# A change to a kernel

A Trainium2 kernel in Tile. Each change is traced through the code before it is run; then its result is given, and at the end why.

## The inputs

From the reference program:

~~~python
kernel_name = 'mk_macaron_d4_jaxref_r8_8adc66'
~~~

The reference program's inputs, by name, type and shape:

~~~text
L0_attn_x: float32 [4, 512, 128]
L0_attn_w_qkv: float32 [384, 128]
L0_attn_w_out: float32 [128, 128]
L0_attn_rel_emb: float32 [129, 8]
L0_ffn_input_patterns: float32 [1024, 128]
L0_ffn_process_input_weights: float32 [512, 1024]
L0_ffn_process_values: float32 [512, 64]
L0_ffn_output_input_weights: float32 [1024, 64]
L0_ffn_output_patterns: float32 [1024, 128]
L1_attn_Wq: float32 [128, 128]
L1_attn_Wk: float32 [128, 128]
L1_attn_Wv: float32 [128, 128]
L1_attn_Wo: float32 [128, 128]
L1_attn_Wb: float32 [128, 16]
L1_attn_bb: float32 [16]
L1_ffn_in_proj_w: float32 [384, 128]
L1_ffn_in_proj_b: float32 [384]
L1_ffn_out_proj_w: float32 [128, 128]
L1_ffn_out_proj_b: float32 [128]
L1_ffn_gate_w: float32 [8, 128]
L1_ffn_gate_b: float32 [8]
L1_ffn_expert_w: float32 [8, 128, 128]
L1_ffn_expert_b: float32 [8, 128]
L1_ffn_ln1_w: float32 [128]
L1_ffn_ln1_b: float32 [128]
L1_ffn_ln2_w: float32 [128]
L1_ffn_ln2_b: float32 [128]
L2_attn_Wqkv: float32 [384, 128]
L2_attn_Wout: float32 [128, 128]
L2_ffn_router_w: float32 [128, 8]
L2_ffn_router_b: float32 [8]
L2_ffn_w1: float32 [8, 128, 1024]
L2_ffn_b1: float32 [8, 1024]
L2_ffn_w2: float32 [8, 512, 128]
L2_ffn_b2: float32 [8, 128]
L3_attn_Wq: float32 [128, 128]
L3_attn_bq: float32 [128]
L3_attn_Wk: float32 [128, 128]
L3_attn_bk: float32 [128]
L3_attn_Wv: float32 [128, 128]
L3_attn_bv: float32 [128]
L3_attn_Wo: float32 [128, 128]
L3_attn_bo: float32 [128]
L3_ffn_wqkv: float32 [2, 128, 1536]
L3_ffn_q_scale: float32 [2, 64]
L3_ffn_k_scale: float32 [2, 64]
L3_ffn_wo: float32 [2, 512, 128]
L3_ffn_ln_g: float32 [2, 128]
L3_ffn_ln_b: float32 [2, 128]
L3_ffn_w1: float32 [2, 128, 682]
L3_ffn_b1: float32 [2, 682]
L3_ffn_w2: float32 [2, 341, 128]
L3_ffn_b2: float32 [2, 128]
~~~

## The kernel

This version passes the check below. Parts that the changes do not touch are left out, as marked.

~~~python
import math
from collections import deque
from contextlib import contextmanager
import numpy as np
import concourse.bass as bass
import concourse.tile as tile
from concourse import mybir
from concourse._compat import with_exitstack
from concourse.bass import ts
from concourse.masks import make_identity
F32, I32 = mybir.dt.float32, mybir.dt.int32
AF = mybir.ActivationFunctionType
ALU = mybir.AluOpType
AX = mybir.AxisListType
P = 128
B, S, D, H, HD = 4, 512, 128, 16, 8
NT = B * S // P
TB = S // P
NEG = -1.0e30
BIG = 3.0e38
GONE = -3.0e38
SC8 = 1.0 / math.sqrt(HD)
HID = int(D * 4 * 2 / 3)
HCH = [(0, 128), (128, 128), (256, HID - 256)]
KI, KP, KO = 128, 64, 128
SLOTS = NT + 7
class Columns:
    def __init__(self, blocks):
        self.at, self.n = {}, 0
        for name, width in blocks:
            self.at[name] = (self.n, self.n + width)
            self.n += width
    def __call__(self, t, name):
        a, b = self.at[name]
        return t[:, a:b]
    def pack(self, parts):
        out = np.zeros((P, self.n), np.float32)
        for name, (a, b) in self.at.items():
            v = np.asarray(parts[name])
            v = v.reshape(v.shape[0], -1)
# ... lines 41 to 47 stand in the diff
W0 = Columns([
    ("ip", 1024), ("piw", 8 * 512), ("pv", 4 * 64), ("oiw", 1024), ("op", 8 * 128),
    ("wqkv", 384), ("wo", 128), ("E", 512),
])
WS = Columns([
    ("1a_w", 400), ("1a_wo", 128),
    ("1f_wq", 128), ("1f_wk", 128), ("1f_wv", 128), ("1f_wo", 128), ("1f_bq", 1), ("1f_bk", 1),
    ("gate", 8), ("ew", 1024), ("eb", 128),
    ("2a_q", 128), ("2a_qs", 128), ("2a_k", 128), ("2a_ks", 128), ("2a_v", 128), ("2a_o", 128),
    ("2f_rw", 8),
])
WS3 = Columns([
    ("3a_q", 128), ("3a_qs", 128), ("3a_k", 128), ("3a_ks", 128), ("3a_v", 128), ("3a_o", 128),
    ("3a_bq", 1), ("3a_bqs", 1), ("3a_bk", 1), ("3a_bks", 1),
])
W2F = Columns([("w1", 1024), ("w2", 4 * 128), ("b1", 8), ("b2", 128)])
W3 = Columns([
    (f"{n}{l}", w)
    for l in range(2)
    for n, w in (
        ("wq", 512), ("wk", 512), ("wv", 512), ("wo", 512), ("w1", 2 * HID), ("w2", 384), ("tab", TB * 256),
# ... lines 69 to 78 left out
def tile_macaron(ctx, tc, x_in, const_in, vec_in, w0_in, ws_in, ws3_in, w2f_in, w3_in, out):
# ... lines 80 to 82 left out
    dram = ctx.enter_context(pool("dram", space=bass.MemoryType.DRAM))
    psum = {}
    @contextmanager
    def banks(name, **bufs):
        with pool(name, space=bass.MemoryType.PSUM) as p:
            psum["pool"], psum["bufs"] = p, bufs or {"s": 4, "t": 2, "m": 2}
            yield
    def bank(tag, name):
        n = 2 if tag in "kqd" else 1
        return psum["pool"].tile([P, n * 512], F32, tag=tag, name=name, bufs=psum["bufs"][tag])
    x = keep.tile([P, NT, D], F32, name="x")
# ... lines 94 to 97 left out
    for a, b in ((W0.at["ip"][0], W0.at["ip"][1]), (W0.at["piw"][0], W0.at["op"][1]), (W0.at["wqkv"][0], W0.n)):
# ... lines 99 to 109 left out
    def const(name):
        return CONST(cst, name)
    CT, ST, causal, kmask, kmax = const("CT"), const("ST"), const("causal"), const("kmask"), const("kmax")
    y = keep.tile([P, NT, D], F32, name="y")
    yT = keep.tile([P, B, S], F32, name="yT")
    yTf = yT.rearrange("p b s -> p (b s)")
    last_evac = [0]
    def evac(dst, src):
        last_evac[0] ^= 1
        if last_evac[0]:
            nc.scalar.copy(dst, src)
        else:
            nc.vector.tensor_copy(dst, src)
    def mm(dst, lhsT, rhs, start=True, stop=True):
        nc.tensor.matmul(dst, lhsT=lhsT, rhs=rhs, start=start, stop=stop)
    def transpose(dst, src):
        return nc.tensor.transpose(dst, src, ident[: src.shape[0], : src.shape[0]])
    def mm_in_order(dst, lhsT, rhs, start=True, stop=True):
        tc.keep_in_program_order(nc.tensor.matmul(dst, lhsT=lhsT, rhs=rhs, start=start, stop=stop))
    def transpose_in_order(dst, src):
        tc.keep_in_program_order(transpose(dst, src))
    def bcast(ap, n):
        return ap[:, :, None].to_broadcast([ap.shape[0], ap.shape[1], n])
    def rows(ap, n):
        return ap[:, None, :].to_broadcast([ap.shape[0], n, ap.shape[1]])
    def inverse_root(sb, dst, src, name, op, c, eng=None):
        n = src.shape[-1]
# ... lines 137 to 139 left out
        eng.tensor_scalar(xx, src, c, None, op)
        eng.tensor_scalar(yy.bitcast(I32), xx.bitcast(I32), -0.5, float(0x5F3759DF), ALU.mult, ALU.add)
        for i in range(3):
            to = dst if i == 2 else yy
            eng.tensor_mul(t, yy, yy)
            if eng is nc.vector:
                eng.scalar_tensor_tensor(t, t, -0.5, xx, ALU.mult, ALU.mult)
                eng.scalar_tensor_tensor(to, t, 1.5, yy, ALU.add, ALU.mult)
# ... lines 148 to 171 left out
    def statistics(src, b, eng=None):
        st = keep.tile([P, TB, 6], F32, tag="ln_st", name="ln_st", bufs=2)
        mv = keep.tile([P, TB, 2], F32, tag="ln_mv", name="ln_mv", bufs=3)
        r = keep.tile([P, TB], F32, tag="ln_r", name="ln_r", bufs=3)
        for t in range(TB):
            nc.vector.bn_stats(st[:, t, :], src[:, b * TB + t, :])
            nc.vector.bn_aggr(mv[:, t, :], st[:, t, :])
        inverse_root(keep, r, mv[:, :, 1], "ir4", ALU.add, 1e-5, eng or nc.gpsimd)
        return mv, r
    def scaled(dst, src, b, stats):
        mv, r = stats
        for t in range(b * TB, b * TB + TB):
            i = t - b * TB
            nc.vector.tensor_scalar(dst[:, t, :], src[:, t, :], mv[:, i, 0:1], r[:, i : i + 1], ALU.subtract, ALU.mult)
    def normalize(dst, src, b, eng=None):
        scaled(dst, src, b, statistics(src, b, eng))
    def turn(b):
        pt = bank("m", "pt_y")
        for t in range(TB):
            transpose_in_order(pt[:, ts(t, P)], y[:, b * TB + t, :])
        nc.scalar.copy(yT[:, b, :], pt)
    clock, chains = [0], []
    def chain(b):
        parts = deque()
        chains.append([b, clock[0], parts])
        return lambda gap, f, products=True: parts.append((gap, f, products))
# ... lines 198 to 202 left out
    def tick(busy=False):
        clock[0] += 1
        for c in list(chains):
            while c[2] and clock[0] >= c[1] + c[2][0][0] and not (busy and c[2][0][2]):
                busy |= c[2][0][2]
                run(c)
    def leave_normed(b, spare, gap, eng=None):
        st = []
        spare(1, lambda: st.append(statistics(x, b, eng)), False)
        def scale():
            scaled(y, x, b, st[0])
            ready.add(b)
        spare(gap, scale, False)
        spare(gap, lambda: turn(b))
# ... lines 217 to 221 left out
    def take(b):
        finish_chains(b)
        if b in ready:
            ready.discard(b)
            return True
        return False
# ... lines 228 to 231 left out
    def begin(sb):
        finish_chains()
        if ready:
            for b in range(B):
                begin_sequence(b)
        else:
            layernorm(sb, y, x)
            to_yT()
    def project_out(sb, o, rec, wo):
        ao = sb.tile([P, D], F32, tag="ao", name="ao", bufs=2)
        if rec is None:
            nc.vector.tensor_copy(ao, o)
        else:
            nc.vector.tensor_mul(
                ao.rearrange("p (h d) -> p h d", d=HD), o.rearrange("p (h d) -> p h d", d=HD), bcast(rec, HD)
            )
        pt = bank("t", "pt_o")
        transpose(pt[:, :D], ao)
        aoT = sb.tile([P, P], F32, tag="aoT", name="aoT", bufs=2)
        nc.scalar.copy(aoT, pt[:, :D])
        po = bank("m", "po")
        mm(po[:, :D], aoT, wo)
        return po[:, :D]
    def softmax_heads(sb, s, n):
        m = s.shape[1]
        mx = sb.tile([P, m], F32, tag="sm_mx", name="sm_mx")
        nc.vector.tensor_reduce(mx, s, AX.X, ALU.max)
        nc.vector.tensor_sub(s, s, bcast(mx, n))
        nc.scalar.activation(s, s, AF.Exp, scale=SC8)
        sm = sb.tile([P, m], F32, tag="sm_sm", name="sm_sm", bufs=2)
        nc.vector.tensor_reduce(sm, s, AX.X, ALU.add)
        nc.vector.reciprocal(sm, sm)
        return sm
    def softmax8(sb, lg):
        r = sb.tile([P, lg.shape[1]], F32, tag="s8", name="s8")
        nc.vector.tensor_reduce(r, lg, AX.X, ALU.max)
        nc.vector.tensor_sub(lg, lg, bcast(r, 8))
        nc.scalar.activation(lg, lg, AF.Exp)
        nc.vector.tensor_reduce(r, lg, AX.X, ALU.add)
        nc.vector.reciprocal(r, r)
        nc.vector.tensor_mul(lg, lg, bcast(r, 8))
    def first_max(sb, g, name):
# ... lines 274 to 276 left out
        nc.vector.tensor_reduce(m, g, AX.X, ALU.max)
        nc.vector.tensor_tensor(oh, g, bcast(m, 8), ALU.is_equal)
        nc.vector.tensor_mul(oh, oh, rows(const("rev"), n))
        nc.vector.tensor_reduce(m, oh, AX.X, ALU.max)
        nc.vector.tensor_tensor(oh, oh, bcast(m, 8), ALU.is_equal)
        return oh
    def l0_ffn(tag):
        with pool(tag) as sb:
            begin(sb)
            acc = sb.tile([P, 8, B], F32, name="acc")
            ip = W0(w0, "ip")
            for c in range(8):
                for b in range(B):
                    pa = bank("s", "pa")
                    mm(pa, ip[:, ts(c, P)], yT[:, b, :])
# ... lines 292 to 314 left out
            for half in range(2):
                pt = bank("t", "pt_a")
                for c in range(4):
                    transpose(pt[:B, ts(c, P)], acc[:, half * 4 + c, :])
                nc.vector.tensor_scalar_mul(ra[:, ts(half, 512)], pt[:B, :], 1.0 / S)
            w, _ = top(ra, 1024, KI, "in")
# ... lines 321 to 323 left out
            for c in range(8):
                mm(pp[:B, :], reprT[:, c, :], piw[:, c, :], c == 0, c == 7)
# ... lines 326 to 331 left out
            nc.scalar.activation(ea, pa, AF.Exp, bias=nm)
            sm = sb.tile([B, 1], F32, name="sm")
            pw = masked(w, ea, 512, "pw", accum_out=sm)
            nc.vector.reciprocal(sm, sm)
            nc.vector.tensor_scalar_mul(pw, pw, sm)
            pwT = columns(pw, 4, "pwT")
            pg = bank("m", "pg")
            pv = W0(w0, "pv").rearrange("p (c n) -> p c n", n=64)
            for c in range(4):
                mm(pg[:64, :B], pv[:, c, :], pwT[:, c, :], c == 0, c == 3)
            agg = sb.tile([64, B], F32, name="agg")
            nc.vector.tensor_copy(agg, pg[:64, :B])
            oa = sb.tile([B, 1024], F32, tag="ra", name="oa")
            oiw = W0(w0, "oiw")
            for half in range(2):
                po = bank("m", "po0")
                mm(po[:B, :], agg, oiw[:64, ts(half, 512)])
                nc.scalar.activation(oa[:, ts(half, 512)], po[:B, :], AF.Gelu)
            w, _ = top(oa, 1024, KO, "out")
            oT = columns(masked(w, oa, 1024, "osel"), 8, "oT")
            po = bank("m", "po1")
            op = W0(w0, "op").rearrange("p (c n) -> p c n", n=D)
            for c in range(8):
                mm(po[:B, :D], oT[:, c, :], op[:, c, :], c == 0, c == 7)
            o4 = sb.tile([B, D], F32, name="o4")
            nc.vector.tensor_copy(o4, po[:B, :D])
            pb = bank("m", "pb")
            selb = const("selb")
            for b in range(B):
                mm(pb[:, ts(b, D)], selb[:B, ts(b, P)], o4)
            for b in range(B):
# ... lines 363 to 459 stand in the diff
            mj = kmask[:, j : j + 1]
            if j % 2:
                nc.scalar.activation(km[:, j, :], src, AF.Identity, scale=mj)
            else:
                nc.vector.tensor_scalar_mul(km[:, j, :], src, mj)
        return km
    LEAD = 5
    VW = HD + 1
    MIX = dict(k=1, q=2, o=1, m=1)
    def marked_keys(sb, src, bias):
        km = sb.tile([P, 4, S], F32, tag="km", name="km", bufs=2)
        for j in range(4):
            mj, bj = kmask[:, j : j + 1], bias[:, j : j + 1]
            if j % 2:
                nc.scalar.activation(km[:, j, :], src, AF.Identity, scale=mj, bias=bj)
            else:
                nc.vector.tensor_scalar(km[:, j, :], src, mj, bj, ALU.mult, ALU.add)
        return km
    def attention_tiles(sb):
        vh, nm = [], []
        for i in range(2):
            v = sb.tile([P, TB, H * VW + 32 - VW], F32, tag=f"vh{i}", name=f"vh{i}")
            nc.gpsimd.memset(v, 1.0)
            vh.append(v)
            n = sb.tile([P, TB, P], F32, tag=f"nm{i}", name=f"nm{i}")
            nc.gpsimd.memset(n, 0.0)
            nm.append(n)
        return vh, nm
    def values(vh, b, wv, bias):
        pv = bank("m", "pv")
        for t in range(TB):
            mm_in_order(pv[:, ts(t, D)], yT[:, b, ts(t, P)], wv)
        b3 = bass.AP(bias.tensor, bias.offset, [list(bias.ap[0]), [0, TB], [HD, H], [1, HD]])
        nc.vector.tensor_add(
            vh[:, :, : H * VW].rearrange("p t (h c) -> p t h c", c=VW)[:, :, :, :HD],
            pv.rearrange("p (t h d) -> p t h d", h=H, d=HD), b3,
        )
    def dense_attention(sb, prepare, finish, wo, masked):
# ... lines 498 to 502 left out
        def seq(b):
            if b not in seqs:
                seqs[b] = {"vh": vhs[b % 2], "ao": sb.tile([P, TB, D], F32, tag="ao", name="ao", bufs=2)}
            return seqs[b]
        def maxima(step, half):
            (b, j), qt = units[step // TB], order[step % TB]
            qT, km = seqs[b]["q"], seqs[b]["k"]
            nk = (qt + 1) * P if masked else S
            pq = bank("q", "pq_at")
            for i in range(2):
                g = half * 2 + i
                mm_in_order(
                    pq[:, i * 512 : i * 512 + nk],
                    qT[32 * g : 32 * g + 32, ts(qt, P)], km[32 * g : 32 * g + 32, j, :nk],
                )
            nm = nms[j % 2]
            if not masked:
                a = nm[:, qt, 0:1]
                to = bass.AP(a.tensor, a.offset + 64 * half + HD * (j ^ 1), [list(a.ap[0]), [32, 2]])
                nc.vector.tensor_reduce(to, pq.rearrange("p (i n) -> p i n", i=2), AX.X, ALU.max)
                return
            for i in range(2):
                at = 64 * half + 32 * i + HD * (j ^ 1)
                s = sb.tile([P, S], F32, tag="s", name="s")
                nc.vector.tensor_tensor_reduce(
                    s[:, :nk], pq[:, i * 512 : i * 512 + nk], causal[:, S - nk :], 1.0, -BIG, ALU.add, ALU.max,
                    nm[:, qt, at : at + 1],
                )
        def queries(u):
            b, j = units[u]
            pm = bank("m", "pm_at")
            for qt in range(TB):
                transpose_in_order(pm[:, ts(qt, P)], nms[j % 2][:, qt, :])
            qx = sb.tile([P, S], F32, tag="qx", name="qx", bufs=2)
            nc.vector.tensor_add(qx, pm, seqs[b]["q"])
            qxs[u] = qx
        def scores(step, half):
            u, kt = step // TB, step % TB
            b, j = units[u]
            q0 = kt * P if masked else 0
            pk = bank("k", "pk_at").rearrange("p (i n) -> p i n", i=2)
            for i in range(2):
                g = half * 2 + i
                mm_in_order(
                    pk[:, i, q0:], seqs[b]["k"][32 * g : 32 * g + 32, j, ts(kt, P)], qxs[u][32 * g : 32 * g + 32, q0:]
                )
            return pk
        def weights(step, half, pk):
            q0 = step % TB * P if masked else 0
            PT = sb.tile([P, 2, S], F32, tag="PT", name="PT", bufs=4)
            nc.scalar.activation(PT[:, :, q0:], pk[:, :, q0:], AF.Exp, scale=SC8)
            if masked:
                d = PT[:, :, q0 : q0 + P]
# ... lines 556 to 558 left out
            PTs[step, half] = PT
        def with_values(step, half):
            u, kt = step // TB, step % TB
            b, j = units[u]
            q0 = kt * P if masked else 0
            if kt == 0 and half == 0:
                pos[u] = bank("o", "po_at")
            PT = PTs.pop((step, half))
            for i in range(2):
                g = half * 2 + i
                at = (4 * g + j) * VW
                mm_in_order(
                    pos[u][32 * g : 32 * g + 32, q0:], seqs[b]["vh"][:, kt, at : at + 32], PT[:, i, q0:],
                    kt == 0, kt == TB - 1,
                )
        def end(u):
            b, j = units[u]
            ao, oT = seqs[b]["ao"], oTs.pop(u)
# ... lines 577 to 580 left out
            rec = sb.tile([P, 16], F32, tag="rec", name="rec", bufs=2)
# ... lines 582 to 585 left out
        def output(b):
            pt = bank("m", "pt_ao")
            for t in range(TB):
                transpose_in_order(pt[:, ts(t, P)], seqs[b]["ao"][:, t, :])
            aoT = sb.tile([P, S], F32, tag="oT", name="aoT")
            nc.scalar.copy(aoT, pt)
            seqs[b]["aoT"] = aoT
        def project(b):
            po = bank("m", "po_ao")
# ... lines 595 to 612 left out
        for n in range(-LEAD, n_steps + 5):
            for half in range(2):
                pk = scores(n, half) if 0 <= n < n_steps else None
# ... lines 616 to 630 left out
    def l1_ffn(tag, xb):
        with pool(tag) as sb, banks(tag + "ps", **MIX):
# ... lines 633 to 635 left out
            def prepare(b, vh, seq):
# ... lines 637 to 640 left out
                def scale():
                    if not seq["ready"]:
                        scaled(y, x, b, seq.pop("stats"))
                def features():
                    if not seq["ready"]:
                        turn(b)
                def rotate():
# ... lines 648 to 650 left out
                    t2 = sb.tile([P, S], F32, tag="s", name="t2")
# ... lines 652 to 654 left out
                def queries():
                    pq = bank("m", "pq1")
                    mm_in_order(pq, WS(ws, "1f_wq"), seq["in"])
                    seq["q"] = sb.tile([P, S], F32, tag="qT", name="qT", bufs=2)
                    nc.scalar.activation(seq["q"], pq, AF.Identity, bias=bq)
                def keys():
                    pk = bank("m", "pk1")
                    mm_in_order(pk, WS(ws, "1f_wk"), seq["in"])
                    kT = sb.tile([P, S], F32, tag="kT", name="kT")
                    nc.scalar.copy(kT, pk)
                    seq["k"] = marked_keys(sb, kT, bkm)
# ... lines 666 to 675 left out
    def l1_experts(sb, b):
        yb, xb = y[:, ts(b, TB), :], x[:, ts(b, TB), :]
# ... lines 678 to 741 left out
    def l1_attn():
        with pool("l1a") as sb, banks("l1aps", d=2, m=3, o=1):
            w, wo = WS(ws, "1a_w"), WS(ws, "1a_wo")
            vms = []
            for i in range(2):
                vms.append(sb.tile([P, TB, 4, D], F32, name=f"vm{i}"))
# ... lines 748 to 764 left out
            def scale(b):
                qkv, vm = seqs[b]["qkv"], vms[b % 2]
                rn = sb.tile([P, TB * 32], F32, tag="rn", name="rn")
                nc.vector.tensor_reduce(rn, seqs[b].pop("sq").rearrange("p t (h d) -> p (t h) d", d=HD), AX.X, ALU.add)
                inverse_root(sb, rn, rn, "ir128", ALU.max, 1e-24)
                beta = sb.tile([P, TB, H], F32, tag="beta", name="beta")
                nc.vector.tensor_add(beta, qkv[:, :, 384:400], rows(VEC(vec, "1a_bb"), TB))
                nc.scalar.activation(beta, beta, AF.Sigmoid)
                qk = qkv[:, :, 0:256].rearrange("p t (h d) -> p t h d", d=HD)
                r4 = rn.rearrange("p (t h) -> p t h", t=TB)[:, :, :, None].to_broadcast([P, TB, 32, HD])
                nc.vector.tensor_mul(qk, qk, r4)
                for t in range(TB):
                    a = vm[:, t, 0, 0:1]
                    to = bass.AP(a.tensor, a.offset, [list(a.ap[0]), [32, 4], [D + HD, 4], [1, HD]])
                    nc.vector.tensor_mul(
                        to, qkv[:, t, 256:384].rearrange("p (g j d) -> p g j d", g=4, j=4),
                        beta[:, t, :].rearrange("p (g j) -> p g j", g=4)[:, :, :, None].to_broadcast([P, 4, 4, HD]),
                    )
# ... lines 783 to 795 left out
                PT = sb.tile([P, H, P], F32, tag="PT", name="PT", bufs=2)
# ... lines 797 to 838 left out
            def output(n):
                b, t = n // TB, n % TB
                pz = bank("m", "pz_1a")
                mm_in_order(pz[:, :D], steps.pop(n)["oT"], wo)
                xt = x[:, b * TB + t, :]
                nc.vector.tensor_add(xt, pz[:, :D], xt)
                if t == TB - 1:
                    leave_normed(b, chain(b), 4)
                    del seqs[b]
# ... lines 848 to 873 left out
            before = sb.tile([P, NT, 8], F32, name="before")
# ... lines 875 to 895 left out
            to = sb.tile([P, NT, 8], F32, name="to")
# ... lines 897 to 962 left out
    def l2_attn():
        with pool("l2a") as sb:
            begin(sb)
            for b in range(B):
# ... lines 967 to 972 left out
                    t2 = sb.tile([P, S], F32, tag="t2", name="t2")
# ... lines 974 to 1006 left out
                rec = softmax_heads(sb, s.rearrange("p t (h k) -> p (t h) k", k=32), 32)
                for t in range(TB):
# ... lines 1009 to 1011 left out
                    PT = sb.tile([P, 4, P], F32, tag="PT", name="PT", bufs=2)
                    evac(PT.rearrange("p a b -> p (a b)"), pt)
                    po = bank("m", "po_2a")
# ... lines 1015 to 1017 left out
                    pr = project_out(sb, po[:, :D], rec[:, ts(t, H)], WS(ws, "2a_o"))
                    xt = x[:, b * TB + t, :]
                    nc.vector.tensor_add(xt, pr, xt)
    def l3_attn():
        with pool("l3a") as sb:
            with banks("l3apa", **MIX):
                def prepare(b, vh, seq):
# ... lines 1025 to 1029 left out
                    def second(n):
                        p2 = bank("m", "p2")
                        mm_in_order(p2, WS3(ws3, f"3a_{n}s"), yT[:, b, :])
                        t2 = sb.tile([P, S], F32, tag="t2", name="t2", bufs=2)
# ... lines 1034 to 1042 left out
                def finish(b, pr):
                    xb = x[:, ts(b, TB), :]
# ... lines 1045 to 1048 left out
    def l3_ffn(w3, tag, first):
        with pool(tag) as sb, banks(tag + "ps", d=3, m=2):
# ... lines 1051 to 1062 left out
            def pair(name):
# ... lines 1064 to 1082 left out
            def project(step):
# ... lines 1084 to 1089 left out
                pv = bank("m", "pv3")
# ... lines 1091 to 1095 left out
                t2 = sb.tile([P, 16, 64], F32, tag="t2", name="t2")
                by_head = lambda v: v.rearrange("p (i h) d -> p i h d", i=2)
                over = lambda v: v[:, :, None, :].to_broadcast([P, 2, 8, v.shape[2]])
# ... lines 1099 to 1117 left out
            def to_features(step):
# ... lines 1119 to 1126 left out
                qT = sb.tile([P, 4, P], F32, tag="qT", name="qT", bufs=3)
# ... lines 1128 to 1133 left out
            def weights(step):
                u, t = step // TB, step % TB
                qT, kT = s_state[step].pop("qT"), u_state[u]["kT"]
                ps = pair("ps3")
                for fc in range(4):
                    for w in range(2):
                        for r in range(2):
                            at = r * 512 + fc * P
# ... lines 1142 to 1147 left out
                mask = const("m3") if t else const("m3f")
# ... lines 1149 to 1152 left out
            def exponentials(step):
                s, nm = s_state[step]["s"], s_state[step].pop("nm")
                sm = sb.tile([P, 8], F32, tag="sm", name="sm", bufs=2)
                for i in range(8):
                    si = s[:, i, :]
                    act(si, si, AF.Exp, bias=nm[:, i : i + 1], accum_out=sm[:, i : i + 1])
                nc.vector.reciprocal(sm, sm)
                nc.gpsimd.tensor_mul(s, s, bcast(sm, P))
            def turn_weights(step):
                s = s_state[step].pop("s")
                pt = pair("pt3")
                for i in range(8):
                    transpose_in_order(pt[:, ts(i, P)], s[:, i, :])
                PT = sb.tile([P, 8, P], F32, tag="PT", name="PT", bufs=2)
                act_copy(PT.rearrange("p h n -> p (h n)"), pt)
                s_state[step]["PT"] = PT
            def with_values(step):
                u, t = step // TB, step % TB
                st = s_state[step]
                PT = st["PT"]
                po = bank("m", "po3")
                for fc in range(4):
                    for w, v in enumerate((st["vb"], st["v"])):
                        for r in range(2):
                            h = 2 * fc + r
                            mm_in_order(
                                po[64 * r : 64 * r + 64, fc * P + w * 64 : fc * P + w * 64 + 64],
                                v[:, ts(h, 64)], PT[:, r * 4 + fc, ts(w, 64)],
                            )
                if t == 0:
                    u_state[u]["oT"] = sb.tile([P, 4, S], F32, tag="oT", name="oT")
                nc.vector.tensor_copy(u_state[u]["oT"][:, :, ts(t, P)], po.rearrange("p (c n) -> p c n", n=P))
                s_state.pop(step - 1, None)
            def attended(u):
# ... lines 1187 to 1189 left out
                for fc in range(4):
                    mm_in_order(pz, W(l, "wo").rearrange("p (c n) -> p c n", n=D)[:, fc, :], oT[:, fc, :], fc == 0, fc == 3)
                z = yT[:, b, :]
# ... lines 1193 to 1196 left out
            def mean(u):
                h2 = u_state[u]["h2"]
                pm = bank("m", "pm")
                mm_in_order(pm, onesm, h2)
# ... lines 1201 to 1204 left out
            def variance(u):
                sq = u_state[u].pop("sq")
                pv = bank("m", "pvar")
                for t in range(TB):
                    mm_in_order(pv[:, 2 * t : 2 * t + 2], sq[:, ts(t, P)], onesm[:, 0:2])
                rs = sb.tile([P, TB], F32, tag="rs", name="rs", bufs=2)
                nc.vector.tensor_copy(rs, pv[:, : 2 * TB].rearrange("p (t i) -> p t i", i=2)[:, :, 0])
                inverse_root(sb, rs, rs, "ir4", ALU.add, 1e-5, nc.gpsimd)
                dg = tmp("dg")
                nc.vector.scalar_tensor_tensor(
                    dg.rearrange("p (t n) -> p t n", n=P), rows(ident, TB), float(D), bcast(rs, P), ALU.mult, ALU.mult
                )
                u_state[u]["dg"] = dg
            def normed(u):
# ... lines 1219 to 1221 left out
                mm_in_order(pb, onesm, u_state[u].pop("dg"))
                nc.vector.tensor_mul(h2, h2, pb)
                nc.vector.tensor_scalar(h2, h2, W(l, "lg"), W(l, "lb"), ALU.mult, ALU.add)
            def hidden(u, c):
                l, b = units[u]
                at, n = HCH[c]
# ... lines 1228 to 1230 left out
                p = pair("pag")
                mm_in_order(p[:n, 0:512], w1[:, HID + at : HID + at + n], h2)
                mm_in_order(p[:n, 512:1024], w1[:, at : at + n], h2)
# ... lines 1234 to 1238 left out
            def close_unit(u):
# ... lines 1240 to 1242 left out
                z = yT[:, b, :]
                pz = bank("m", "pz2")
                for c, (_, n) in enumerate(HCH):
                    mm_in_order(pz, w2[:n, c, :], hh[:n, c, :], c == 0, c == 2)
                nc.vector.scalar_tensor_tensor(z, pz, W(l, "b2"), z, ALU.add, ALU.add)
                del u_state[u]
            def leave(b):
                pt = bank("m", "pt_z")
                for t in range(TB):
                    transpose_in_order(pt[:, ts(t, P)], yT[:, b, ts(t, P)])
                xb = x[:, ts(b, TB), :].rearrange("p t d -> p (t d)")
                nc.vector.scalar_tensor_tensor(xb, pt, 0.5, xb, ALU.mult, ALU.add)
                if first:
                    leave_normed(b, chain(b), 4)
                else:
                    nc.sync.dma_start(out[:, ts(b, TB), :], x[:, ts(b, TB), :])
            if first:
                for l in range(2):
                    tab = W(l, "tab").rearrange("p (t n) -> p t n", t=TB)
                    nc.vector.tensor_mul(tab, tab, rows(VEC(vec, f"3f_s{l}"), TB))
            parts = [
                (attended, 10, 2), (mean, 10, 4), (variance, 11, 0), (normed, 11, 4), (lambda u: hidden(u, 0), 12, 2),
                (lambda u: hidden(u, 1), 12, 3), (lambda u: hidden(u, 2), 12, 5), (close_unit, 13, 2),
                (lambda u: leave(units[u][1]) if units[u][0] else None, 13, 5),
            ]
            later = {}
            for u in range(len(units)):
                for f, after, place in parts:
                    later.setdefault((u * TB + after, place), []).append((f, u))
                later.setdefault((u * TB - 2, 0), []).append((norm_unit, u))
                later.setdefault((u * TB - 1, 0), []).append((open_unit, u))
            for n in range(-2, n_steps + 14):
                for place, (part, lag) in enumerate((
                    (project, 0), (exponentials, 4), (to_features, 2), (weights, 3), (turn_weights, 5), (with_values, 6)
                )):
                    for f, u in later.pop((n, place), ()):
                        f(u)
                    if 0 <= n - lag < n_steps:
                        part(n - lag)
                    tick()
            assert not later, later
    with pool("ws") as wp:
        ws = wp.tile([P, WS.n], F32, name="ws")
        nc.sync.dma_start(ws, ws_in)
        with banks("ps0"):
            l0_ffn("l0f")
            l0_attn()
            l0_ffn("l0g")
        w3 = keep.tile([P, WA], F32, tag="wa", name="w3")
        nc.sync.dma_start(w3[:, : W3.n], w3_in)
        with pool("l1x") as xb:
            l1_ffn("l1f", xb)
            l1_attn()
            l1_ffn("l1g", xb)
            l2_ffn("l2f")
        with banks("ps2"):
            l2_attn()
        l2_ffn("l2g")
    l3_ffn(w3, "l3f", True)
    l3_attn()
    l3_ffn(w3, "l3g", False)
def _constants():
    f = np.float32
    p = np.arange(P)
    pos = np.arange(S, dtype=f)
# ... lines 1308 to 1317 stand in the diff
    selb = np.zeros((B, B, P), f)
    selb[np.arange(B), np.arange(B), :] = 1.0
    perm = np.zeros((P, P), f)
    perm[p, p ^ 1] = 1.0
# ... lines 1322 to 1328 stand in the diff
        "bd8": (f8[:, None] == f8[None, :]).astype(f),
        "pm2": (p[:, None] // 64 == f8[None, :] % 2).astype(f),
        "pm4": (p[:, None] // 32 == f8[None, :] % 4).astype(f),
        "perm": perm, "kmask": ((p[:, None] % 32) // HD == np.arange(4)[None, :]).astype(f),
        "kmax": -((p[:, None] % 32) == HD * (np.arange(4)[None, :] ^ 1)).astype(f),
        "rev": np.broadcast_to(8.0 - np.arange(8), (P, 8)), "selb": selb,
        "iota": np.broadcast_to(np.arange(128), (P, 128)), "row1": p[:, None] * NT + np.arange(NT)[None, :] + 1,
        "spare": (p + B * S + 1)[:, None], "lower8": np.broadcast_to(np.tri(8, 8, -1)[None], (P, 8, 8)),
    })
def _rotary_tables():
    f = np.float32
    half = np.arange(0, 64, 2, dtype=f)
    inv = (f(1.0) / np.power(f(10000.0), half / f(64))).astype(f)
    t = np.arange(S, dtype=f)
    freqs = (t[:, None] * inv[None, :]).astype(f)
    freqs = np.concatenate([freqs, freqs], -1).astype(np.float64)
    base = ((half + f(0.4 * 64)) / f(1.4 * 64)).astype(f).astype(np.float64)
    power = (t - S // 2).astype(np.float64) / 32.0
    scale = base[None, :] ** power[:, None]
    scale = np.concatenate([scale, scale], -1)
    sign = np.where(np.arange(64) < 32, -1.0, 1.0)[None, :]
    c, s = np.cos(freqs), np.sin(freqs) * sign
    tabs = np.stack([8 * c * scale, c / scale, 8 * s * scale, s / scale], 1).astype(f)
# ... lines 1352 to 1354 left out
def _layouts(d):
    p1 = np.arange(D) ^ 1
    col = lambda v: v.reshape(-1, 1)
    qkv0 = d["L0_attn_w_qkv"]
    E = np.zeros((H, HD, H, 32), np.float32)
    for h in range(H):
        E[h, :, h, :] = d["L0_attn_rel_emb"][33:65].T
    w0 = W0.pack({
        "ip": d["L0_ffn_input_patterns"].T, "piw": _chunks(d["L0_ffn_process_input_weights"].T),
        "pv": _chunks(d["L0_ffn_process_values"]), "oiw": d["L0_ffn_output_input_weights"].T,
        "op": _chunks(d["L0_ffn_output_patterns"]), "wqkv": qkv0.T, "wo": d["L0_attn_w_out"].T,
        "E": E.reshape(D, H * 32),
# ... lines 1367 to 1389 left out
    sw = (np.arange(64) + 32) % 64
    tab = _rotary_tables()
    w3, scales = {}, []
    for l in range(2):
# ... lines 1394 to 1400 left out
        parts = {
            "wq": q, "wk": k, "tab": tab, "wv": qkv[:, 1024:1536],
            "wo": _chunks(d["L3_ffn_wo"][l]), "w1": d["L3_ffn_w1"][l], "w2": _chunks(w2p),
# ... lines 1404 to 1406 left out
        w3 |= {f"{n}{l}": v for n, v in parts.items()}
# ... lines 1408 to 1413 left out
    x = d["L0_attn_x"].reshape(NT, P, D).transpose(1, 0, 2)
    arrays = {
        "x": x, "const": _constants(), "vec": vec, "w0": w0, "ws": WS.pack(ws), "ws3": WS3.pack(ws3),
# ... lines 1417 to 1419 left out
def kernel(**inputs):
# ... lines 1421 to 1424 left out
    args = [
        nc.dram_tensor(n, a.shape, mybir.dt.from_np(a.dtype), kind="ExternalInput").ap() for n, a in arrays.items()
    ]
    args.append(nc.dram_tensor("out_0_dram", (P, NT, D), F32, kind="ExternalOutput").ap())
# ... lines 1429 to 1433 left out
~~~

## The check

Each version is built for the chip and then run in the instruction-level simulator with its race detector on. The run must end, and the outputs must be finite and agree with the reference within bounds. A version can fail by a data race, a semaphore race, a deadlock, NaN or inf, wrong values, a read of memory that it has not written, or a refusal by the build. The simulator fills memory that was never written with NaN and refuses most reads of bytes that still belong to an earlier tile. Tile gives a tile its slot at its first write; tiles of one tag take their slots in the order in which the code first writes them, while other ready work may be reordered; a deadlock over slots is found when the kernel is built. The race detector takes semaphore waits and drains, with what follows from them, as order. Queue order serves between TensorE's matmuls and transposes, except in the row-tile case below; on another engine it does not order a compute instruction's write after an earlier compute instruction's read, whatever the distance. It also counts as data races, when nothing orders them, two engines on one PSUM bank and 32-partition quadrant, reads included; two matmuls from different row tiles of one tiling mode into one bank and quadrant; and two Pool instructions in which different Q7 cores both read or both write the same 16 partitions, the cores being counted from each operand's start partition. A wait on an engine's compute instruction covers its earlier compute instructions. Most reads of SBUF or PSUM bytes last written under another tensor's name are refused, padding included.

## Change 1, to the kernel above

~~~diff
--- before.py
+++ after.py
@@ -41,7 +41,7 @@
             out[: v.shape[0], a : a + v.shape[1]] = v
         return out
 CONST = Columns([
-    ("CT", S), ("ST", S), ("causal", S), ("m0", 64), ("m0f", 64), ("m2", 32), ("m3", 128), ("m3f", 128),
+    ("CT", S), ("ST", S), ("causal", S), ("m0o", 32), ("m2", 32), ("m3", 128), ("m3f", 128),
     ("m1", 128), ("bd8", 128), ("pm2", 128), ("pm4", 128), ("perm", 128), ("kmask", 4), ("kmax", 4),
     ("rev", 8), ("selb", 4 * 128), ("iota", 128), ("row1", NT), ("spare", 1), ("lower8", 64),
 ])
@@ -363,97 +363,168 @@
                 xb = x[:, ts(b, TB), :]
                 nc.vector.scalar_tensor_tensor(xb, rows(pb[:, ts(b, D)], TB), 0.5, xb, ALU.mult, ALU.add)
     def l0_attn():
+        pin = tc.keep_in_program_order
         with pool("l0a") as sb:
-            begin(sb)
             wqkv, wo, E = W0(w0, "wqkv"), W0(w0, "wo"), W0(w0, "E")
-            zero = sb.tile([1, 16], F32, name="zero")
-            nc.gpsimd.memset(zero, 0.0)
+            qes, v2s, kms = [], [], []
+            for i in range(3):
+                qes.append(sb.tile([P, H, 64], F32, name=f"qe{i}"))
+                nc.gpsimd.memset(qes[i], NEG)
+            for i in range(2):
+                v2s.append(sb.tile([P, 16, 8, 2 * VW], F32, name=f"v2{i}"))
+                nc.gpsimd.memset(v2s[i], 0.0)
+                nc.gpsimd.memset(v2s[i][0:64, :, :, HD : HD + 1], 1.0)
+                nc.gpsimd.memset(v2s[i][64:128, :, :, VW + HD : 2 * VW], 1.0)
+                kms.append(sb.tile([P, 4, 32 + S], F32, name=f"km{i}"))
+                nc.gpsimd.memset(kms[i][:, :, 0:32], 0.0)
+            skews = []
             for b in range(B):
+                skews.append(dram.tile([1, 32 + S * 1024], F32, tag=f"skew{b}", name=f"skew{b}"))
+                nc.sync.dma_start(skews[b][:, 0:32], qes[0][0:1, 0, 32:64])
+            stats, qT, steps, rel, ao, aoT = {}, {}, {}, {}, {}, {}
+            def stat(b):
+                stats[b] = None if take(b) else statistics(x, b, None if b else nc.vector)
+            def scale(b):
+                if stats[b]:
+                    scaled(y, x, b, stats[b])
+            def features(b):
+                if stats[b]:
+                    turn(b)
+            def queries(b):
                 pq = bank("m", "pq")
-                mm(pq, wqkv[:, 0:128], yT[:, b, :])
-                qT = sb.tile([P, S], F32, tag="qT", name="qT", bufs=2)
-                nc.scalar.copy(qT, pq)
-                skew = dram.tile([1, 16 + S * 512], F32, tag="skew", name="skew", bufs=2)
-                nc.scalar.dma_start(skew[:, 0:16], zero)
+                mm_in_order(pq, wqkv[:, 0:128], yT[:, b, :])
+                qT[b] = sb.tile([P, S], F32, tag="qT", name="qT", bufs=2)
+                pin(nc.scalar.copy(qT[b], pq))
+            def relative(n):
+                b, t = n // TB, n % TB
+                pe = bank("m", "pe")
+                mm_in_order(pe, qT[b][:, ts(t, P)], E)
+                qe, pe3 = qes[n % 3][:, :, 0:32], pe.rearrange("p (h o) -> p h o", o=32)
+                if t == 0:
+                    pin(nc.vector.tensor_add(qe, pe3, rows(const("m0o"), H)))
+                else:
+                    pin(nc.scalar.copy(qe, pe3))
+                at = 32 + t * P * 1024
+                nc.sync.dma_start(
+                    skews[b][0, at : at + P * 1024].rearrange("(p n) -> p n", p=P), qes[n % 3].rearrange("p h o -> p (h o)")
+                )
+            def relative_by_key(n):
+                b, t = n // TB, n % TB
+                if n % 2 == 0:
+                    rel[n // 2] = sb.tile([P, 2, 1024], F32, tag="rel", name="rel", bufs=3)
+                flat = skews[b][0, 0:1]
+                for c in range(4):
+                    src = bass.AP(flat.tensor, flat.offset + 31 + (t * P + 32 * c) * 1024, [[1023, 32], [1, 1024]])
+                    nc.sync.dma_start(rel[n // 2][32 * c : 32 * c + 32, n % 2, :], src)
+            def keys(b):
+                pk = bank("m", "pk")
+                mm_in_order(pk, wqkv[:, 128:256], yT[:, b, :])
+                for j in range(4):
+                    to, mj = kms[b % 2][:, j, 32:], kmask[:, j : j + 1]
+                    if j % 2:
+                        pin(nc.scalar.activation(to, pk, AF.Copy, scale=mj))
+                    else:
+                        pin(nc.vector.tensor_scalar_mul(to, pk, mj))
+            def values(b, n4):
+                pv = bank("m", "pv")
+                for i in range(4):
+                    n = n4 * 4 + i
+                    m = 64 if n else 32
+                    for a in range(0, P, m):
+                        k = max(32 * n - 32, 0)
+                        mm_in_order(pv[a : a + m, ts(i, D)], yT[:, b, k : k + m], wqkv[:, 256:384])
+                to = v2s[b % 2][:, ts(n4, 4), :, :].rearrange("p n g c -> p (n g) c")
+                src = pv.rearrange("p (n g d) -> p n g d", g=2, d=HD)
+                if n4 % 2:
+                    for h in range(2):
+                        pin(nc.scalar.copy(to[64 * h : 64 * h + 64, :, VW * h : VW * h + HD], src[64 * h : 64 * h + 64, :, h, :]))
+                else:
+                    a = const("pm2")
+                    mask = bass.AP(a.tensor, a.offset, [list(a.ap[0]), [0, 32], [HD, 2], [1, HD]])
+                    pin(nc.vector.tensor_mul(to.rearrange("p n (g c) -> p n g c", c=VW)[:, :, :, :HD], src, mask))
+            def scores(n):
+                if n % 2:
+                    return
+                b = n // TB
+                pg = [bank("s", "pg0") for _ in range(4)]
+                for t2 in range(2):
+                    for c in range(4):
+                        for g in range(4):
+                            k = 32 * ((n % TB + t2) * 4 + c)
+                            mm_in_order(
+                                pg[g][32 * c : 32 * c + 32, ts(t2, 256)].rearrange("p (j k) -> p j k", k=64),
+                                qT[b][32 * g : 32 * g + 32, k : k + 32], kms[b % 2][32 * g : 32 * g + 32, :, k : k + 64],
+                            )
+                s = sb.tile([P, 2, H, 64], F32, tag="s", name="s", bufs=3)
+                for g in range(4):
+                    pin(nc.vector.tensor_add(
+                        s[:, :, ts(g, 4), :].rearrange("p t h k -> p t (h k)"),
+                        pg[g].rearrange("p (t n) -> p t n", t=2), rel[n // 2][:, :, ts(g, 256)],
+                    ))
+                for i in range(2):
+                    mx = sb.tile([P, H], F32, tag="mx", name="mx", bufs=3)
+                    si = s[:, i, :, :]
+                    pin(nc.vector.tensor_reduce(mx, si, AX.X, ALU.max))
+                    nc.gpsimd.tensor_sub(si, si, bcast(mx, 64))
+                    steps[n + i] = si
+            def exponentials(n):
+                pin(nc.scalar.activation(steps[n], steps[n], AF.Exp, scale=SC8))
+            def turn_weights(n):
+                s = steps[n].rearrange("p (a h) k -> p a (h k)", h=2)
+                PT = sb.tile([P, 8, P], F32, tag="PT", name="PT", bufs=2)
+                for half in range(2):
+                    pt = bank("t", "pt0")
+                    for i in range(4):
+                        transpose_in_order(pt[:, ts(i, P)], s[:, 4 * half + i, :])
+                    pin(nc.scalar.copy(PT[:, ts(half, 4), :].rearrange("p a b -> p (a b)"), pt))
+                steps[n] = PT
+            def with_values(n):
+                b, t = n // TB, n % TB
+                PT = steps.pop(n)
+                po = bank("m", "po_l0")
+                for hp in range(8):
+                    for c in range(4):
+                        mm_in_order(
+                            po[32 * c : 32 * c + 32, ts(hp, 2 * VW)], PT[:, hp, ts(c, 32)], v2s[b % 2][:, t * 4 + c, hp, :]
+                        )
+                o = po[:, : H * VW].rearrange("p (h c) -> p h c", c=VW)
+                rec = sb.tile([P, H], F32, tag="rec", name="rec", bufs=2)
+                pin(nc.vector.reciprocal(rec, o[:, :, HD]))
+                if t == 0:
+                    ao[b] = sb.tile([P, TB, D], F32, tag="ao", name="ao", bufs=2)
+                pin(nc.vector.tensor_mul(ao[b][:, t, :].rearrange("p (h d) -> p h d", d=HD), o[:, :, :HD], bcast(rec, HD)))
+            def turn_sums(b):
+                pt = bank("m", "pt_o")
                 for t in range(TB):
-                    pe = bank("m", "pe")
-                    mm(pe, qT[:, ts(t, P)], E)
-                    qe = sb.tile([P, 512], F32, tag="qe", name="qe", bufs=2)
-                    evac(qe, pe)
-                    at = 16 + t * P * 512
-                    nc.sync.dma_start(skew[0, at : at + P * 512].rearrange("(p n) -> p n", p=P), qe)
-                rel = sb.tile([P, TB, 544], F32, tag="rel", name="rel")
-                flat = skew[0, 0:1]
-                for c in range(4):
-                    src = bass.AP(flat.tensor, flat.offset + 15 + c * 32 * 512, [[511, 32], [P * 512, TB], [1, 544]])
-                    nc.sync.dma_start(rel[32 * c : 32 * c + 32, :, :], src)
-                pk = bank("m", "pk")
-                mm(pk, wqkv[:, 128:256], yT[:, b, :])
-                km = sb.tile([P, 4, 32 + S], F32, tag="km", name="km")
-                nc.gpsimd.memset(km[:, :, 0:32], 0.0)
-                for j in range(4):
-                    if j % 2:
-                        nc.scalar.activation(km[:, j, 32:], pk, AF.Copy, scale=kmask[:, j : j + 1])
-                    else:
-                        nc.vector.tensor_scalar_mul(km[:, j, 32:], pk, kmask[:, j : j + 1])
-                v2 = sb.tile([P, 16, D], F32, tag="v2", name="v2")
-                for n4 in range(4):
-                    pv = bank("t", "pv")
-                    for i in range(4):
-                        n = n4 * 4 + i
-                        for half in range(2):
-                            if n == 0:
-                                for lo in range(2):
-                                    a = 64 * half + 32 * lo
-                                    mm(pv[a : a + 32, ts(i, D)], yT[:, b, 0:32], wqkv[:, 256:384])
-                            else:
-                                a = 64 * half
-                                mm(pv[a : a + 64, ts(i, D)], yT[:, b, 32 * n - 32 : 32 * n + 32], wqkv[:, 256:384])
-                    nc.vector.tensor_mul(
-                        v2[:, ts(n4, 4), :], pv.rearrange("p (n d) -> p n d", d=D), rows(const("pm2"), 4)
-                    )
-                for pair in range(TB // 2):
-                    relm = sb.tile([P, 2, 1024], F32, tag="relm", name="relm")
-                    sall = sb.tile([P, 2, 1024], F32, tag="s", name="s")
-                    for t2 in range(2):
-                        t = pair * 2 + t2
-                        r0 = rel[:, t, 0:1]
-                        over = bass.AP(r0.tensor, r0.offset, [list(r0.ap[0]), [32, H], [1, 64]])
-                        mask = const("m0f") if t == 0 else const("m0")
-                        nc.gpsimd.tensor_add(relm[:, t2, :].rearrange("p (h k) -> p h k", k=64), over, rows(mask, H))
-                    for g in range(4):
-                        pg = bank("s", "pg0")
-                        for t2 in range(2):
-                            for c in range(4):
-                                n = (pair * 2 + t2) * 4 + c
-                                mm(
-                                    pg[32 * c : 32 * c + 32, ts(t2, 256)].rearrange("p (j k) -> p j k", k=64),
-                                    qT[32 * g : 32 * g + 32, ts(n, 32)],
-                                    km[32 * g : 32 * g + 32, :, 32 * n : 32 * n + 64],
-                                )
-                        nc.vector.tensor_add(
-                            sall[:, :, ts(g, 256)], pg.rearrange("p (t n) -> p t n", t=2), relm[:, :, ts(g, 256)]
-                        )
-                    rec = softmax_heads(sb, sall.rearrange("p t (h k) -> p (t h) k", k=64), 64)
-                    for t2 in range(2):
-                        t = pair * 2 + t2
-                        PT = sb.tile([P, 8, P], F32, tag="PT", name="PT")
-                        for q4 in range(2):
-                            pt = bank("t", "pt0")
-                            for i in range(4):
-                                transpose(pt[:, ts(i, P)], sall[:, t2, ts(q4 * 4 + i, P)])
-                            evac(PT[:, ts(q4, 4), :].rearrange("p a b -> p (a b)"), pt)
-                        po = bank("m", "po_l0")
-                        for hp in range(8):
-                            for c in range(4):
-                                mm(
-                                    po[32 * c : 32 * c + 32, ts(hp, 16)],
-                                    PT[:, hp, ts(c, 32)],
-                                    v2[:, t * 4 + c, ts(hp, 16)],
-                                )
-                        pr = project_out(sb, po[:, :D], rec[:, ts(t2, H)], wo)
-                        xt = x[:, b * TB + t, :]
-                        nc.vector.tensor_add(xt, pr, xt)
+                    transpose_in_order(pt[:, ts(t, P)], ao[b][:, t, :])
+                aoT[b] = sb.tile([P, S], F32, tag="aoT", name="aoT", bufs=2)
+                pin(nc.scalar.copy(aoT[b], pt))
+            def output(b):
+                po = bank("m", "po")
+                for t in range(TB):
+                    mm_in_order(po[:, ts(t, D)], aoT[b][:, ts(t, P)], wo)
+                xb = x[:, ts(b, TB), :].rearrange("p t d -> p (t d)")
+                pin(nc.vector.tensor_add(xb, po, xb))
+                leave_normed(b, chain(b), 4)
+            parts = [
+                (stat, -9, 4), (scale, -8, 4), (features, -7, 4), (queries, -6, 4), (keys, -4, 4),
+                (lambda b: values(b, 0), -3, 4), (lambda b: values(b, 1), -2, 4), (lambda b: values(b, 2), -1, 4),
+                (lambda b: values(b, 3), 0, 4), (turn_sums, 7, 4), (output, 7, 6),
+            ]
+            stages = (
+                (scores, 0), (exponentials, 1), (relative, -4), (turn_weights, 2), (None, 0), (with_values, 3),
+                (relative_by_key, -3),
+            )
+            for n in range(-9, NT + 4):
+                for place, (part, lag) in enumerate(stages):
+                    if part and 0 <= n - lag < NT:
+                        part(n - lag)
+                    for f, at, when in parts:
+                        b, rest = divmod(n - at, TB)
+                        if place == when and not rest and 0 <= b < B:
+                            f(b)
+                    if n >= 0 or place == 0:
+                        tick()
     def masked_keys(sb, src):
         km = sb.tile([P, 4, S], F32, tag="km", name="km", bufs=2)
         for j in range(4):
@@ -1308,10 +1379,9 @@
     inv = (f(1.0) / np.power(f(10000.0), np.arange(0, HD, 2, dtype=f) / f(HD))).astype(f)
     ang = (pos[None, :] * inv[(p % HD) // 2][:, None]).astype(f).astype(np.float64)
     i, k = np.arange(P)[:, None], np.arange(S)[None, :]
+    k32, k128 = np.arange(32)[None, :], np.arange(128)[None, :]
     i32, i64 = (p % 32)[:, None], (p % 64)[:, None]
-    k64, k32, k128 = np.arange(64)[None, :], np.arange(32)[None, :], np.arange(128)[None, :]
-    m0 = (k64 > i32) & (k64 <= i32 + 32)
-    m0f = m0 & ((p[:, None] >= 32) | (k64 >= 32))
+    m0o = (p[:, None] < 32) & (k32 < 31 - i32)
     f8 = np.arange(128) // HD
     m3 = np.where(k128 < 64, k128 >= i64, k128 - 64 <= i64)
     m3f = m3 & ((p[:, None] >= 64) | (k128 >= 64))
@@ -1322,7 +1392,7 @@
     return CONST.pack({
         "CT": np.cos(ang), "ST": np.sin(ang) * np.where(p % 2 == 0, -1.0, 1.0)[:, None],
         "causal": np.where(k <= i + S - P, 0.0, NEG),
-        "m0": np.where(m0, 0.0, NEG), "m0f": np.where(m0f, 0.0, NEG),
+        "m0o": np.where(m0o, NEG, 0.0),
         "m2": np.where(k32 <= i32, 0.0, NEG),
         "m3": np.where(m3, 0.0, NEG), "m3f": np.where(m3f, 0.0, NEG),
         "m1": (i <= np.arange(P)[None, :]).astype(f),
~~~

### Trace

1. Hunks.
- `CONST`: `m0`, `m0f` (64 each) replaced by `m0o` (32).
- `l0_attn`: rewritten as a software pipeline over 16 steps. New tiles: `qe0..2` [P,16,64], `v20/v21` [P,16,8,18], `km0/km1`, DRAM `skew0..3`, tags `rel` (3), `s` (3), `mx`, `PT`, `rec`, `ao`, `aoT`. PSUM tags `s` (4), `t` (2), `m` (2). `begin(sb)` is replaced by `stat/scale/features`, and `leave_normed` is added at the end.
- `_constants`: `m0o` defined; `k64`, `m0`, `m0f` removed.
- Pack: `m0o` as NEG where true.

2. Names. `VW` is bound after the `def` but before the call `l0_attn()`, so the closure finds 9. `k32`, `k128` stay defined for `m2`, `m3`.

3. SBUF per partition in `l0a`, in bytes.
- New: qe 12288, v2 18432, km 17408, qT 4096, rel 24576, s 24576, PT 8192, ao 4096, aoT 4096, mx and rec about 320. Total about 118,100.
- Old: qT 4096, qe 4096, rel 8704, km 8704, v2 8192, relm 8192, s 8192, PT 4096, ao/aoT 2048. Total about 56,500, plus whatever `begin` took.
- Outside: x, y, yT 24,576; tag `wa` at least `W0.n` = 8448 floats = 33,792; `ws` 3506 floats = 14,024; `cst` about 3380 floats = 13,500. That is about 86,000, giving about 204,000 against roughly 213,000 usable.
- `WA`, `vec` and the place of `ws3` are left out. The printed `W3` blocks give 2×(2048+682+384+1024) = 8276 floats plus unseen small blocks, close to 8448. The total cannot be completed; about 9,000 bytes remain for the unseen tiles.

4. Skew arithmetic. Row r is written at 32 + r·1024 + 64h + o, with values for o<32 and NEG for o≥32. The read for row i of block c, column m = 64h+k, is at 31 + base + 1023i + m = 32 + (base + 1024i) + 64h + (k−i−1).
- For k−i−1 in 0..31 the value is found, the old window `k64 > i32 & k64 <= i32 + 32`.
- For 32..62 it is NEG.
- For negative offsets, down to −32, it falls in the NEG half of head h−1, or of head 15 of the previous row.
- For r=0, h=0, k=0 the address is 31, written by `dma_start(skews[b][:, 0:32], qes[0][0:1, 0, 32:64])`, which is NEG.
- Highest address for c=3, i=31: 31 + base + 31·1023 + 1023 = base + 32767, below the block end base + 32 + 32768. No later tile is needed.

5. `m0o`. The old `m0f` masked k<32 for p<32; with o = k−i−1 this is o < 31−i, exactly `k32 < 31 - i32`. It is added only at `t == 0`. Row 0 keeps o=31, so no row is fully masked. NEG minus a finite maximum, scaled, gives exp = 0 and stays finite.

6. Order of the skew traffic. `relative(j)` is traced at n=j−4, place 2; `relative_by_key(j)` at n=j−3, place 6, after `relative(j+1)`. Reads follow the writes of tiles j and j−1. `queries(0)` at n=−6 precedes `relative(0)` at −4; `queries(1)` at n=−2 precedes `relative(4)` at 0. `scores(0)` needs `rel[0]` slots 0 and 1, filled at n=−3 and −2. `scores(14)` needs j=15, filled at n=12.

7. Slot lifetimes.
- `qT` bufs 2: qT[b] is written at 4b−6 and last read by `scores(4b+2)`. qT[b+2] is written at 4b+2, place 4, after place 0. It closes narrowly, but in the right order.
- `rel` bufs 3: rel[k] lives from n=2k−3 to 2k; rel[k+3] starts at 2k+3.
- `s`: allocated at n, last read by `turn_weights(n+1)` at n+3; two live.
- `PT`: written at n+2 place 3, read at n+3 place 5; PT(n+1) is written at n+3 place 3; two live with bufs 2.
- `kms[b%2]`: rewritten at 4b+4, last read at 4b+2.
- `v2s[b%2]`: group n4 is rewritten at 4b+5+n4 place 4; block t=n4 of b was read at 4b+n4+3. Each group is read two steps before its rewrite. `values(b,3)` at 4b precedes its use at 4b+6.
- `ao`: filled by 4b+6 place 5, turned at 4b+7 place 4; ao[b+1] begins at place 5. For b=3, n=19 is the last trip of `range(-9, 20)`, so `turn_sums(3)` and `output(3)` run.

8. PSUM, row tiles. The Trainium skill, page PSUM — Partial Sum Buffer, states that different row tiles must not write one bank and quadrant together. In `scores`, row tile g writes only `pg[g]`, four live tiles in four banks. At the next `scores`, could `pg[0]` take the bank of an earlier `pg[3]`? That slot is released after the VectorE add, which waited on those matmuls, so a semaphore chain orders them. Each matmul has start and stop set, so no accumulation group is broken; data of other columns stay.

9. PSUM, two engines. `keys` reads `pk` from VectorE and ScalarE alternately; Tile serialises same-bank pairs of two engines within one tile. `values` uses one engine per bank. `pe` has one reader. Banks: 4+2+2 = 8, with `pv` moved to `m`; each `m` tile is consumed inside its own function.

10. `values`. n=0: m=32, a=0,32,64,96, k=0; rows 0–31 hold stand-in values that meet masked weights, rows 32–63 hold keys 0–31. n=15: k=448, slice 448:512. All 128 partitions are written. `to` is [P,32,18], `src` [P,32,2,8]. `pm2[p, col]` = (p//64 == (col//8)%2), so the mask at 8h+d selects h = p//64. The odd groups copy partitions 64h.. into columns 9h..9h+7, and the other half keeps the memset 0. The ones sit at column 8 (partitions 0–63) and 17 (64–127); neither write touches them. After the transpose, partitions are (head parity, k), so `o[:, :, HD]` is each head's sum. `po` uses 144 columns, all written.

11. Pool neighbours. The memsets on `[0:64]` and `[64:128]` follow the full memset of the same tile, a write after write that Tile orders. Could the two half memsets count as different cores on the same partitions? They cover disjoint partitions. `gpsimd.tensor_sub` has SBUF operands starting at partition 0, after the VectorE maximum.

12. Normalisation. `l0_ffn` prints no `leave_normed`, so `take(b)` is False and `statistics` runs. `stat(b)` at 4b−9, `scale` at 4b−8: one `ln_mv` live, plus that of the chain from `output`, within bufs 3. The chain rewrites y and yT of b after n=4b+7; yT[b] was last read at 4b. `begin` in `l0g` finishes chains; `begin_sequence` is left out.

13. Weighing. No fault follows from the printed lines. The open points, in order, are SBUF space (step 3, about 9,000 bytes unaccounted) and slot waits among pinned instructions, where every release found precedes the next first write in traced order. The riskiest new access is the skewed DRAM read reaching address 31, closed by the NEG header DMA into `skews[b][:, 0:32]`. The version is expected to pass.

Verdict before the run: it passes the check (chance of passing: 66 in 100).

### Result

The version passed the check.

## Why change 1 passed

A near version failed with a data race:

~~~text
PsumBankConflict: PSUM bank conflict (core 0): PE WRITE(pg0_731) and the earlier PE WRITE(pg0_731) both use PSUM bank 3, partitions 0-31, and nothing orders them: the earlier instruction is PE instruction #144 and engine PE is only synchronized with PE instructions through #126. PSUM collision: two Tensor Engine matmuls from different row tiles (stationary operands at SBUF partitions 0 and 32, tiling mode 32x32) write the same PSUM bank quadrant (partitions 0-31 and 0-31) without ordering. The PE array runs different row tiles of one tiling mode concurrently; on trn2 this is NRT error 1004 (PSUM_COLLISION) at 4 or more fp32 columns per matmul and silently wrong sums at 1-2 columns.
[cut]
~~~

From that version to this one (the hunks that bear on the fault; 4 others are left out):

~~~diff
--- before.py
+++ after.py
@@ -443,33 +444,43 @@
                     pin(nc.vector.tensor_mul(to.rearrange("p n (g c) -> p n g c", c=VW)[:, :, :, :HD], src, mask))
             def scores(n):
-                b, t = n // TB, n % TB
-                pg = bank("d", "pg0")
-                for c in range(4):
-                    for g in range(4):
-                        k = 32 * (t * 4 + c)
-                        mm_in_order(
-                            pg[32 * c : 32 * c + 32, ts(g, 256)].rearrange("p (j k) -> p j k", k=64),
-                            qT[b][32 * g : 32 * g + 32, k : k + 32], kms[b % 2][32 * g : 32 * g + 32, :, k : k + 64],
-                        )
-                s = sb.tile([P, H, 64], F32, tag="s", name="s", bufs=4)
-                mx = sb.tile([P, H], F32, tag="mx", name="mx", bufs=3)
-                pin(nc.vector.tensor_add(s.rearrange("p h k -> p (h k)"), pg, rel.pop(n)))
-                pin(nc.vector.tensor_reduce(mx, s, AX.X, ALU.max))
-                nc.gpsimd.tensor_sub(s, s, bcast(mx, 64))
-                steps[n] = s
+                if n % 2:
+                    return
+                b = n // TB
+                pg = [bank("s", "pg0") for _ in range(4)]
+                for t2 in range(2):
+                    for c in range(4):
+                        for g in range(4):
+                            k = 32 * ((n % TB + t2) * 4 + c)
+                            mm_in_order(
+                                pg[g][32 * c : 32 * c + 32, ts(t2, 256)].rearrange("p (j k) -> p j k", k=64),
+                                qT[b][32 * g : 32 * g + 32, k : k + 32], kms[b % 2][32 * g : 32 * g + 32, :, k : k + 64],
+                            )
+                s = sb.tile([P, 2, H, 64], F32, tag="s", name="s", bufs=3)
+                for g in range(4):
+                    pin(nc.vector.tensor_add(
+                        s[:, :, ts(g, 4), :].rearrange("p t h k -> p t (h k)"),
+                        pg[g].rearrange("p (t n) -> p t n", t=2), rel[n // 2][:, :, ts(g, 256)],
+                    ))
+                for i in range(2):
+                    mx = sb.tile([P, H], F32, tag="mx", name="mx", bufs=3)
+                    si = s[:, i, :, :]
+                    pin(nc.vector.tensor_reduce(mx, si, AX.X, ALU.max))
+                    nc.gpsimd.tensor_sub(si, si, bcast(mx, 64))
+                    steps[n + i] = si
             def exponentials(n):
                 pin(nc.scalar.activation(steps[n], steps[n], AF.Exp, scale=SC8))
             def turn_weights(n):
                 s = steps[n].rearrange("p (a h) k -> p a (h k)", h=2)
-                pt = bank("d", "pt0")
-                for i in range(8):
-                    transpose_in_order(pt[:, ts(i, P)], s[:, i, :])
                 PT = sb.tile([P, 8, P], F32, tag="PT", name="PT", bufs=2)
-                pin(nc.scalar.copy(PT.rearrange("p a b -> p (a b)"), pt))
+                for half in range(2):
+                    pt = bank("t", "pt0")
+                    for i in range(4):
+                        transpose_in_order(pt[:, ts(i, P)], s[:, 4 * half + i, :])
+                    pin(nc.scalar.copy(PT[:, ts(half, 4), :].rearrange("p a b -> p (a b)"), pt))
                 steps[n] = PT
             def with_values(n):
                 b, t = n // TB, n % TB
                 PT = steps.pop(n)
-                po = bank("o", "po_l0")
+                po = bank("m", "po_l0")
                 for hp in range(8):
                     for c in range(4):
~~~

The place most likely to break is the score matmuls in `scores`. The stationary operand `qT[b][32 * g : 32 * g + 32, k : k + 32]` starts at partition 32g, so the innermost loop over `g` issues four row tiles back to back into the same quadrant `c`. The rule stands in the message, and the Trainium skill, page PSUM — Partial Sum Buffer, agrees: different row tiles of one tiling mode must not write one bank and quadrant without ordering. Queue order does not serve there.

The near version used one two-bank tile, `pg = bank("d", "pg0")`, with output columns `ts(g, 256)`. Row tiles g=0 and g=1 take columns 0–255 and 256–511, both in the first bank of 512. For c=0 this matches the message: operands at partitions 0 and 32, both writing partitions 0-31 of bank 3 in `pg0_731`.

The passing version has `pg = [bank("s", "pg0") for _ in range(4)]` and writes `pg[g][...]`. Each row tile owns a bank, whose two halves `ts(t2, 256)` hold two steps of the same g. The old code was protected the same way, with `pg = bank("s", "pg0")` inside `for g in range(4)`. No chip run is shown.

The trace in hindsight. Step 8 decided it: "row tile g writes only `pg[g]`, four live tiles in four banks", which is the rule the near version broke.

Step 12 holds in "one `ln_mv` live" on the printed lines. `stat(b)` is at n=4b−9 and `scale(b)` at 4b−8 holds one, but `if stats[b]:` and `take` depend on `ready`, and `l0_ffn` is partly left out; it rested on unprinted lines rather than being shown wrong. Step 3 also rested on the unprinted `WA`, `vec` and `ws3`.

Recounted, step 3 is false in two sizes: the printed `WS` blocks sum to 2978 floats (11,912 bytes), not 3506, and the new `CONST` blocks to 3233 floats (12,932 bytes), not about 3380. The outside total is then about 83,200 bytes, and about 11,700 bytes, not 9,000, remain for the unseen tiles, so the error was on the safe side. The remark on step 12 is a dependence only. The result settles SBUF space and the slot waits, in the build and the simulator.

To carry over. When a rewrite makes matmuls with stationary operands at partitions 0, 32, 64 and 96 adjacent on TensorE, map each output's columns to 512-float banks and check that no two row tiles share a bank and quadrant; a two-bank PSUM tile split into four 256-column parts puts two row tiles in each bank.
